# A change to a kernel

A Trainium2 kernel in raw Bass. Each change is traced through the code before it is run; then its result is given, and at the end why.

## The inputs

The reference program's inputs, by name, type and shape:

~~~text
L0_attn_a_x: float32 [16, 512, 128]
L0_attn_a_Wq: float32 [128, 128]
L0_attn_a_Wk: float32 [128, 128]
L0_attn_a_Wv: float32 [128, 128]
L0_attn_b_Wq: float32 [128, 1024]
L0_attn_b_Wk: float32 [128, 1024]
L0_attn_b_Wv: float32 [128, 1024]
L0_attn_b_Wo: float32 [1024, 128]
L0_attn_b_bo: float32 [128]
L0_ffn_centroids: float32 [8, 128]
L0_ffn_gamma: float32 [8, 128]
L0_ffn_beta: float32 [8, 128]
L0_ffn_W1: float32 [8, 512, 128]
L0_ffn_b1: float32 [8, 512]
L0_ffn_W2: float32 [8, 128, 512]
L0_ffn_b2: float32 [8, 128]
L1_attn_a_Wq: float32 [128, 128]
L1_attn_a_Wk: float32 [128, 128]
L1_attn_a_Wv: float32 [128, 128]
L1_attn_a_Wf: float32 [128, 128]
L1_attn_a_g_w: float32 [128]
L1_attn_a_Wo: float32 [128, 128]
L1_attn_b_A: float32 [128, 16, 16]
L1_attn_b_Bp: float32 [128, 16]
L1_attn_b_Cp: float32 [128, 16]
L1_attn_b_Dp: float32 [128]
L1_attn_b_Wg: float32 [128, 128]
L1_attn_b_bg: float32 [128]
L1_attn_b_gamma: float32 [128]
L1_attn_b_beta: float32 [128]
L1_ffn_W_fc: float32 [512, 128]
L1_ffn_ln_w: float32 [512]
L1_ffn_ln_b: float32 [512]
L1_ffn_W_proj: float32 [128, 512]
~~~

## The kernel

This version passes the check below. Parts that the changes do not touch are left out, as marked.

~~~python
import numpy as np
import concourse.bass as bass
from concourse import mybir
from contextlib import ExitStack
F32 = mybir.dt.float32
BF16 = mybir.dt.bfloat16
ALU = mybir.AluOpType
ACT = mybir.ActivationFunctionType
AX = mybir.AxisListType
P = 128
D = 128
NB, S = 16, 512
T = NB * S // P
EPS = 1e-5
# ... lines 15 to 41 left out
        self.ones = sb("ones", [P, P], F32)
# ... lines 43 to 80 left out
class RowNorm:
    def __init__(self, core, ctx, name, slots=2):
        nc = self.nc = core.nc
        self.core, self.slots = core, slots
        sb = lambda n, s: ctx.enter_context(nc.sbuf_tensor(f"{name}_{n}", s, F32))
        sem = lambda n: core.semaphore(f"{name}_{n}")
# ... lines 87 to 143 left out
        for turn in range(turns):
# ... lines 145 to 154 left out
def ternary_ffn(core, name, w_fc, ln_w, ln_b, w_proj, kept, given=None):
    nc, X = core.nc, core.X
    H = w_fc.shape[0]
# ... lines 158 to 161 left out
    with ExitStack() as ctx:
        ctx.callback(core.release_semaphores)
        sb = lambda n, s, d=F32: ctx.enter_context(nc.sbuf_tensor(f"{name}_{n}", s, d))
        pb = lambda n, k=1: ctx.enter_context(nc.psum_tensor(f"{name}_{n}", [P, 512 * k], F32))
        sem = lambda n: core.semaphore(f"{name}_{n}")
# ... lines 167 to 188 left out
        ps_t = [pb(f"ps_t{i}") for i in range(2)]
# ... lines 190 to 195 left out
        gelu_done, shift_done, g_normed, g_turned, gT_ready, projected, added = (
            sem(n) for n in ("gelu_done", "shift_done", "g_normed", "g_turned", "gT_ready", "projected", "added"))
# ... lines 198 to 201 left out
        NORM_X, TURN_X, EXPAND, GELU, STATS_G, NORM_G, CONTRACT, ADD = 2, 3, 4, 5, 6, 9, 10, 11
# ... lines 203 to 212 left out
        with nc.Block() as block:
            @block.sync
            def _(sp):
# ... lines 216 to 224 left out
                for j in range(3) if given else ():
                    sp.wait_ge(added, 16 * (j + 1))
# ... lines 227 to 233 left out
            def _(dve):
                def weights():
# ... lines 236 to 247 left out
                    for k, w in enumerate((wfc, wpj)):
                        flat = w[:].rearrange("p c d -> p (c d)")
# ... lines 250 to 258 left out
                    nc.vector.tensor_copy(offset[:], ps_t[0][:, 0:D]).then_inc(offset_done, 1)
# ... lines 260 to 275 left out
                def variances(k):
# ... lines 277 to 280 left out
                    nc.vector.tensor_scalar(ve[:, r, :], mv[:, r, :, 1], EPS, None, ALU.add).then_inc(var_done, 1)
# ... lines 282 to 286 left out
                def add(t, s):
# ... lines 288 to 290 left out
                    nc.vector.tensor_tensor(xt, ps_y[s][:, 0:D], xt, ALU.add).then_inc(added, 1)
# ... lines 292 to 332 left out
            def _(pe):
                def weights():
                    pe.wait_ge(prep, 2)
                    nc.tensor.matmul(ps_a[0][:, 0:2], core.ones[:], mean_abs[:], start=True, stop=True).then_inc(prep_pe, 1)
# ... lines 337 to 363 left out
                def contract(t, s):
                    pe.wait_ge(gT_ready, t + 1)
                    wait(pe, added, t - 1)
# ... lines 367 to 371 left out
            def _(act):
                def copy_xT(t, s):
                    act.wait_ge(x_turned, t + 1)
                    wait(act, hidden, t - 1)
                    nc.scalar.copy(xnT[:, s, :], ps_a[s][:, 0:P]).then_inc(xT_ready, 1)
# ... lines 377 to 386 left out
                def copy_gT(t, s):
                    act.wait_ge(g_turned, t + 1)
                    wait(act, projected, t - 1)
                    nc.scalar.copy(gT[:, s, :], ps_t[s][:, 0:H]).then_inc(gT_ready, 1)
# ... lines 391 to 397 left out
def expert_ffn(core, name, centroids, gamma, beta, W1, b1, W2, b2):
# ... lines 399 to 401 left out
    E, H = W1.shape[0], W1.shape[1]
    HC, TC = H // P, 4
# ... lines 404 to 410 left out
    APPLY, ADD, ROUTE, SLOT, SEND = 1, 2, 2, 3, 5
    rows = nc.dram_tensor(f"{name}_rows", (E * ROOM + (E - 1) * P, ROW), F32, kind="Internal").ap()
    back = nc.dram_tensor(f"{name}_back", (TOKENS + (2 * E - 1) * P, D), F32, kind="Internal").ap()
    with ExitStack() as ctx:
        ctx.callback(core.release_semaphores)
        sb = lambda n, s, d=F32: ctx.enter_context(nc.sbuf_tensor(f"{name}_{n}", s, d))
        sem = lambda n: core.semaphore(f"{name}_{n}")
        bank = [ctx.enter_context(nc.psum_tensor(f"{name}_bank{i}", [P, 512], F32)) for i in range(8)]
# ... lines 419 to 422 left out
        before, onesb = sb("before", [P, P], BF16), sb("onesb", [P, P], BF16)
# ... lines 424 to 451 left out
        sg = {n: sem(n) for n in names}
# ... lines 453 to 458 left out
        ps_t, ps_h, ps_y = bank[0:2], bank[2:4], bank[6:8]
# ... lines 460 to 462 left out
        turn = lambda i, ring: 16 * (i // ring + 1)
# ... lines 464 to 466 left out
        with nc.Block() as block:
            @block.sync
            def _(sp):
# ... lines 470 to 493 left out
                for i in range(NBLK):
# ... lines 495 to 500 left out
                    if i >= HS:
                        sp.wait_ge(y_out[(i - HS) % OUTS], turn(i - HS, OUTS))
# ... lines 503 to 505 left out
                for r in range(OUTS):
                    last = NBLK - 1 - (NBLK - 1 - r) % OUTS
                    sp.wait_ge(y_out[r], turn(last, OUTS))
# ... lines 509 to 511 left out
            def _(pool):
                ms, io = nc.gpsimd.memset, nc.gpsimd.iota
                ms(before[:], 1.0).then_inc(sg["consts"], 1)
# ... lines 515 to 536 left out
                for s in range(NG + SEND):
                    if s < NG:
                        pool.wait_ge(sg["var_done"], 2 * (s + 1))
                        wait(pool, sg["again_done"], s - 1)
                        flat = lambda m: m[:, s % 2].rearrange("p k c -> p (k c)")
                        nc.gpsimd.tensor_tensor(flat(rr), flat(ve), core.minus_half[:], ALU.pow).then_inc(sg["r_done"], 1)
# ... lines 543 to 549 left out
            def _(pe):
# ... lines 551 to 557 left out
                def turn_weights(k):
                    pe.wait_ge(raw_in[k % 4], turn(k, 4))
# ... lines 560 to 615 left out
                for s in range(NBLK + 3):
                    if s < NBLK:
                        i = s
                        pe.wait_ge(hs_in[i % HS], turn(i, HS))
                        wait(pe, sg["hT_ready"], i - 1)
                        nc.tensor.transpose(ps_t[i % 2][:, 0:P], hs[:, i % HS, 0:D], core.ident[:]).then_inc(sg["h_turned"], 1)
                    if 0 <= s - 1 < NBLK:
# ... lines 623 to 629 left out
                        pe.wait_ge(own_in[i % OWN], turn(i, OWN))
# ... lines 631 to 635 left out
                    if 0 <= s - 3 < NBLK:
# ... lines 637 to 642 left out
                        last.then_inc(sg["y_in"], 1)
            @block.scalar
            def _(act_e):
                act_e.wait_ge(sg["cgb_done"], 1)
                def copy_weights(k):
                    act_e.wait_ge(sg["w_turned"], k + 1)
                    dst = w1T[:, k // 2, :] if k % 2 == 0 else w2T[:, k // 2].rearrange("p c d -> p (c d)")
                    nc.scalar.copy(dst, ps_w[k % 2][:]).then_inc(sg["w_out"], 1)
# ... lines 651 to 653 left out
                def copy_rows(g):
                    act_e.wait_ge(sg["x_turned"], g + 1)
                    wait(act_e, sg["scored"], g - 1)
                    nc.scalar.copy(xnT[:, g % 2, :], ps_x[g % 2][:]).then_inc(sg["xnT_ready"], 1)
# ... lines 658 to 675 left out
                for s in range(NBLK + 2):
                    if s < NBLK:
# ... lines 678 to 680 left out
                        nc.scalar.copy(hT[:, i % 2, :], ps_t[i % 2][:, 0:P]).then_inc(sg["hT_ready"], 1)
                    if s >= 2:
                        i = s - 2
                        act_e.wait_ge(sg["act_done"], i + 1)
                        wait(act_e, sg["y_in"], i - 1)
                        nc.scalar.activation(actT[:, i % 2].rearrange("p c t -> p (c t)"), act[:, i % 2, :], ACT.Relu).then_inc(sg["actT_ready"], 1)
            @block.vector
            def _(dve):
# ... lines 689 to 691 left out
                def stats(g):
# ... lines 693 to 699 left out
                    nc.vector.tensor_scalar(ve[:, r, 0, :], mv[:, r, :, 1], EPS, None, ALU.add).then_inc(sg["var_done"], 1)
                    nc.vector.tensor_scalar(ve[:, r, 1, :], mv[:, r, :, 1], 1.0 + EPS, EPS * EPS, ALU.mult, ALU.add).then_inc(sg["var_done"], 1)
# ... lines 702 to 786 left out
                for s in range(NBLK + 3):
# ... lines 788 to 799 left out
                    if s >= 3:
                        i = s - 3
                        dve.wait_ge(sg["y_in"], i + 1)
                        if i >= OUTS:
                            dve.wait_ge(y_out[i % OUTS], turn(i - OUTS, OUTS))
# ... lines 805 to 839 left out
def channel_ssm(core, name, given):
# ... lines 841 to 855 left out
    with ExitStack() as ctx:
        ctx.callback(core.release_semaphores)
        sb = lambda n, s, d=F32: ctx.enter_context(nc.sbuf_tensor(f"{name}_{n}", s, d))
        pb = lambda n: ctx.enter_context(nc.psum_tensor(f"{name}_{n}", [P, 512], F32))
        sem = lambda n: core.semaphore(f"{name}_{n}")
# ... lines 861 to 874 left out
        sg = {n: sem(n) for n in names}
        LEVELS = 7
        ZEROS = 4
        def need(engine, signal, i, each=1):
            if i >= 0:
                engine.wait_ge(sg[signal], each * (i + 1))
# ... lines 881 to 896 left out
        with nc.Block() as block_:
# ... lines 898 to 912 left out
            def _(act):
# ... lines 914 to 924 left out
                def body(u, l, h, b0, b1, b2, b3, b4):
# ... lines 926 to 939 left out
                    if b2 is not None:
                        need(act, "x_turned", b2)
                        need(act, "z_in", b2 - 2)
                        nc.scalar.copy(xnT[:, b2 % 2, :], ps_x[:]).then_inc(sg["xT_ready"], 1)
# ... lines 944 to 1026 left out
            def _(dve):
# ... lines 1028 to 1046 left out
                def body(u, l, h, b0, b1, b2, b3, b4):
# ... lines 1048 to 1082 left out
                    if b0 is not None:
# ... lines 1084 to 1093 left out
                        nc.vector.tensor_scalar(var[:, b0 % 2, :], mv[:, b0 % 2, :, 1], EPS, None, ALU.add).then_inc(sg["var_done"], 1)
                units(body)
    with ExitStack() as ctx:
        ctx.callback(core.release_semaphores)
        sb = lambda n, s, d=F32: ctx.enter_context(nc.sbuf_tensor(f"{name}_{n}", s, d))
        pb = lambda n: ctx.enter_context(nc.psum_tensor(f"{name}_{n}", [P, 512], F32))
        sem = lambda n: core.semaphore(f"{name}_r_{n}")
# ... lines 1101 to 1108 left out
        x_turned, u_in, y_in, z_in = sem("x_turned"), sem("u_in"), sem("y_in"), sem("z_in")
        x_ready, u_ready, y_ready, z_ready = both("x_ready"), both("u_ready"), both("y_ready"), both("z_ready")
        names = ("beta_added", "parts_done", "mean_done", "var_done", "rs_done", "nb_done", "normed", "scaled", "added")
        sg = {n: sem(n) for n in names}
        COPIES, SUMS = 9, 9
        def need(engine, signal, i, each=1):
            if i >= 0:
                engine.wait_ge(sg[signal], each * (i + 1))
# ... lines 1117 to 1128 left out
        with nc.Block() as block:
            @block.tensor
            def _(pe):
                def turn(g):
                    copied(pe, x_ready, g - 1)
                    for j in range(J):
                        last = nc.tensor.transpose(ps_x[:, j * P:(j + 1) * P], X[:, j * C + g, :], core.ident[:])
                    last.then_inc(x_turned, 1)
# ... lines 1137 to 1151 left out
                def out(g):
                    copied(pe, u_ready, g, COPIES, COPIES - 1)
                    by_chunk = lambda m: m.rearrange("p (b n) -> p b n", n=NCH)
                    nc.tensor.matmul(by_chunk(ps_y[g % 2][:])[:, :, 1:], mats[:, g, OUT, :], by_chunk(uT[:, g % 3, :])[:, :, 0:NCH - 1], start=False, stop=True,
                                     skip_group_check=True).then_inc(y_in, 1)
# ... lines 1157 to 1189 left out
            def evacuate(eng, op, side, k, next_, now, one, two):
                mine = lambda g: g is not None and g % 2 == side
                def copy_u(g, n):
                    eng.wait_ge(u_in, u_count(g, n))
                    if n == 0:
                        if g >= 3:
                            eng.wait_ge(y_in, g - 2)
# ... lines 1197 to 1202 left out
                if mine(two):
                    eng.wait_ge(y_in, two + 1)
# ... lines 1205 to 1211 left out
                if mine(next_):
                    eng.wait_ge(x_turned, next_ + 1)
                    if next_ >= 3:
                        eng.wait_ge(y_in, next_ - 2)
# ... lines 1216 to 1260 left out
            def _(dve):
# ... lines 1262 to 1265 left out
                for i in range(NBT + 3):
# ... lines 1267 to 1271 left out
                    if i < NBT:
# ... lines 1273 to 1280 left out
                        nc.vector.tensor_scalar(var[:, i % 2, :], mv[:, i % 2, :, 1], EPS, None, ALU.add).then_inc(sg["var_done"], 1)
                    if i >= 3:
# ... lines 1283 to 1285 left out
                        nc.vector.tensor_tensor(xb, xb, ys[:, b % 2], ALU.add).then_inc(sg["added"], 1)
# ... lines 1287 to 1292 left out
def gated_slots(core, name, Wq, Wk, Wv, Wf, g_w, Wo, causal_in, go_on_in):
    nc, X = core.nc, core.X
    H, K = 4, 32
    BL = 32
    NBK = S // BL
    TC = S // P
# ... lines 1299 to 1301 left out
    EXPAND = 64
    with ExitStack() as ctx:
        ctx.callback(core.release_semaphores)
        sb = lambda n, s, d=F32: ctx.enter_context(nc.sbuf_tensor(f"{name}_{n}", s, d))
        pb = lambda n, k=1: ctx.enter_context(nc.psum_tensor(f"{name}_{n}", [P, 512 * k], F32))
        sem = lambda n: core.semaphore(f"{name}_{n}")
        w_raw, wT = sb("w_raw", [P, 5, D]), sb("wT", [P, 5, D])
# ... lines 1309 to 1314 left out
        kT, kn, vn = sb("kT", [P, S]), sb("kn", [P, 2, TC, P]), sb("vn", [P, 3, TC, P])
# ... lines 1316 to 1319 left out
        e_mid, carry = sb("e_mid", [P, NBK]), sb("carry", [P, 2, K, NBK])
        am1, am2 = sb("am1", [P, S]), sb("am2", [P, S])
        am1x, am2x = sb("am1x", [P, 4, TC, H, BL]), sb("am2x", [P, 4, TC, H, BL])
        s1, s1T, s2 = sb("s1", [P, K, NBK]), sb("s1T", [P, NBK, K]), sb("s2", [P, K, NBK])
        okT, ok, ex, qv, q2T = (sb(n, [P, S]) for n in ("okT", "ok", "ex", "qv", "q2T"))
        mx, total, inverse = (sb(n, [P, TC * H]) for n in ("mx", "total", "inverse"))
        q2m = sb("q2m", [P, H, S])
        oT, osq = sb("oT", [P, S]), sb("osq", [P, S])
        ovar, ors = sb("ovar", [P, TC]), sb("ors", [P, TC])
        ps_m, ps_q, ps_z, ps_t, ps_a, ps_o1, ps_o2 = (pb(f"ps_{n}") for n in ("m", "q", "z", "t", "a", "o1", "o2"))
        ps_r = ctx.enter_context(nc.psum_tensor(f"{name}_ps_r", [P, K, NBK], F32))
        loaded, prep, zeroed_pool, zeroed_dve, carry_zeroed = sem("loaded"), sem("prep"), sem("zeroed_pool"), sem("zeroed_dve"), sem("carry_zeroed")
        names = ("parts_done", "mean_done", "var_done", "rs_done", "shift_done", "x_normed", "x_turned", "xT_ready",
# ... lines 1333 to 1335 left out
                 "ok_done", "ok_turned", "max_done", "sub_done", "ex_done", "total_done", "inverse_done", "qv_done", "qv_turned", "q2_done",
                 "a2_in", "am2_done", "o2_in", "o_done", "osq_done", "ss_in", "ovar_done", "ors_done", "y_in", "added",
                 "qm_landed", "kx_landed", "vx_landed", "am1x_landed", "q2m_landed", "am2x_landed")
        sg = {n: sem(n) for n in names}
        def need(engine, signal, i, each=1):
            if i >= 0:
                engine.wait_ge(sg[signal], each * (min(i, NB - 1) + 1))
# ... lines 1343 to 1345 left out
        live = lambda i: 0 <= i < NB
# ... lines 1347 to 1349 left out
        flat = lambda m: m.rearrange("p k j -> p (k j)")
        with nc.Block() as block:
            @block.sync
            def _(sp):
# ... lines 1354 to 1366 left out
                def body(i0, i1, i2, i3, i4):
# ... lines 1368 to 1372 left out
                    if live(i2):
                        need(sp, "vn_ready", i2)
                        need(sp, "sumv_in", i4)
                        spread(tiles(vx[:, i2 % 2]), vn[:, i2 % 3].rearrange("p c d -> p (c d)"), "vx_landed")
                    if live(i1):
                        need(sp, "qn_ready", i1)
                        need(sp, "o1_in", i4)
                        spread(qm[:, i1 % 3], qn[:], "qm_landed")
                    if live(i2):
# ... lines 1382 to 1384 left out
                        need(sp, "kn_ready", i2)
                        need(sp, "sumk_in", i3)
                        spread(tiles(kx[:]), kn[:, i2 % 2].rearrange("p c d -> p (c d)"), "kx_landed")
                    if live(i3):
                        need(sp, "q2_done", i3)
                        need(sp, "o2_in", i4)
                        spread(q2m[:], q2T[:], "q2m_landed")
                        need(sp, "am2_done", i3)
                        spread(masked(am2x[:]), am2[:], "am2x_landed")
                steps(body)
            @block.tensor
            def _(pe):
                pe.wait_ge(loaded, 128)
                for n in range(5):
                    last = nc.tensor.transpose((ps_a if n < 4 else ps_t)[:, n % 4 * P:n % 4 * P + P], w_raw[:, n, :], core.ident[:])
                last.then_inc(prep, 1)
                pe.wait_ge(prep, 2)
                def turn(bank, src, signal):
                    for c in range(TC):
                        last = nc.tensor.transpose(bank[:, c * P:(c + 1) * P], src(c), core.ident[:])
                    last.then_inc(sg[signal], 1)
# ... lines 1406 to 1411 left out
                def sums(values, signal):
                    for c in range(TC):
                        for h in range(H):
                            at = slice(h * K, (h + 1) * K)
                            last = nc.tensor.matmul(ps_r[at, :, c * 4:(c + 1) * 4].rearrange("p k j -> p j k"), bn[:, c, at],
                                                    values[:, :, c, at], start=True, stop=True)
                    last.then_inc(sg[signal], 1)
                def inside(out, values, masked):
                    for c in range(TC):
                        for h in range(H):
                            at = slice(h * K, (h + 1) * K)
                            last = nc.tensor.matmul(out[at, c * P:(c + 1) * P], values[:, c, at], masked[:, :, c, h, :],
                                                    start=(c == 0), stop=False, skip_group_check=True)
                    return last
                def before(out, state, queries, signal):
                    for n in range(1, NBK):
                        at = slice(n * BL, (n + 1) * BL)
                        for h in range(H):
                            last = nc.tensor.matmul(out[h * K:(h + 1) * K, at], state(n), queries[:, h, at],
# ... lines 1431 to 1462 stand in the diff
                        need(pe, "qm_landed", i1, EXPAND)
# ... lines 1464 to 1477 stand in the diff
                    if live(i2):
                        need(pe, "b_done", i2)
                        need(pe, "q2_done", i3)
                        need(pe, "kn_ready", i1)
                        turn(ps_t, lambda c: bT[:, i2 % 2, c * P:(c + 1) * P], "b_turned")
                    if live(i0):
                        need(pe, "x_normed", i0)
                        need(pe, "added", i4)
                        need(pe, "kT_ready", i1)
                        turn(ps_m, lambda c: xn[:, c, :], "x_turned")
                    if live(i2):
                        need(pe, "am1x_landed", i2, EXPAND)
                        need(pe, "bn_ready", i2)
                        need(pe, "ok_done", i3)
                        inside(ps_o1, bn, am1x).then_inc(sg["in1_in"], 1)
                    if live(i3):
                        need(pe, "q2m_landed", i3, EXPAND)
                        need(pe, "am1_done", i1)
                        need(pe, "am2_done", i4)
                        scores(bT[:, i3 % 2], q2m, "a2_in")
                    if live(i2):
                        need(pe, "kx_landed", i2, EXPAND)
                        need(pe, "state2_done", i3)
                        sums(kx, "sumk_in")
                    if live(i0):
                        need(pe, "xT_ready", i0)
                        nc.tensor.matmul(ps_m[:], wT[:, 1, :], xT[:], start=True, stop=True).then_inc(sg["k_in"], 1)
                        need(pe, "vn_ready", i1)
                        nc.tensor.matmul(ps_q[:], wT[:, 0, :], xT[:], start=True, stop=True).then_inc(sg["q_in"], 1)
                        need(pe, "kT_ready", i0)
# ... lines 1508 to 1518 stand in the diff
                def body(i0, i1, i2, i3, i4):
                    if live(i1):
                        need(act, "q_in", i1)
                        need(act, "qm_landed", i2, EXPAND)
                        nc.scalar.activation(qn[:], ps_q[:], ACT.Silu).then_inc(sg["qn_ready"], 1)
                    if live(i4):
                        need(act, "o2_in", i4)
                        need(act, "y_in", i4 - 1)
                        need(act, "osq_done", i4 - 1)
                        nc.scalar.activation(oT[:], ps_o2[:], ACT.Silu).then_inc(sg["o_done"], 1)
                    if live(i1):
                        need(act, "k_turned", i1)
                        need(act, "kx_landed", i3, EXPAND)
                        nc.scalar.copy(kn[:, i1 % 2].rearrange("p c d -> p (c d)"), ps_t[:]).then_inc(sg["kn_ready"], 1)
                    if live(i2):
                        need(act, "d_done", i2)
                        need(act, "b_done", i3)
                        need(act, "carry_done", i3)
                        need(act, "q2_done", i4)
                        nc.scalar.activation(sT[:], f[:], ACT.Exp, scale=NORM)
                        nc.scalar.activation(e_mid[:], blocks(gs[:])[:, :, BL // 2 - 1], ACT.Exp, scale=NORM)
                        nc.scalar.activation(ek[:], dk[:], ACT.Exp, scale=NORM)
                        nc.scalar.activation(eqT[:, i2 % 2], dq[:], ACT.Exp, scale=NORM).then_inc(sg["exps_done"], 1)
                    if live(i3):
                        need(act, "sub_done", i3)
                        need(act, "qv_done", i4)
# ... lines 1545 to 1557 left out
                    if live(i2):
                        need(act, "b_turned", i2)
                        need(act, "sumv_in", i3)
                        nc.scalar.copy(bn[:].rearrange("p c d -> p (c d)"), ps_t[:]).then_inc(sg["bn_ready"], 1)
                    if live(i1):
                        need(act, "ze_done", i1)
                        need(act, "f_done", i2)
                        nc.scalar.activation(zl[:], za[:], ACT.Ln, bias=core.ones[:, 0:1]).then_inc(sg["log_done"], 1)
                    if live(i0):
# ... lines 1567 to 1569 left out
                        nc.scalar.copy(xT[:], ps_m[:]).then_inc(sg["xT_ready"], 1)
                    if live(i1):
                        need(act, "v_in", i1)
                        need(act, "o2_in", i4)
                        need(act, "vx_landed", i4, EXPAND)
                        nc.scalar.activation(vn[:, i1 % 3].rearrange("p c d -> p (c d)"), ps_q[:], ACT.Silu).then_inc(sg["vn_ready"], 1)
                    if live(i0):
                        need(act, "k_in", i0)
                        need(act, "a1_in", i1)
                        need(act, "k_turned", i1)
                        nc.scalar.activation(kT[:], ps_m[:], ACT.Silu).then_inc(sg["kT_ready"], 1)
                steps(body)
            @block.gpsimd
            def _(pool):
                def body(i0, i1, i2, i3, i4):
                    if live(i4):
                        need(pool, "o_done", i4)
                        need(pool, "ss_in", i4 - 1)
                        nc.gpsimd.tensor_tensor(osq[:], oT[:], oT[:], ALU.mult).then_inc(sg["osq_done"], 1)
                    if live(i0):
                        need(pool, "var_done", i0)
                        need(pool, "x_normed", i1)
                        need(pool, "shift_done", i1)
                        nc.gpsimd.tensor_tensor(rs[:], var[:], core.minus_half[:, 0:TC], ALU.pow).then_inc(sg["rs_done"], 1)
                    if i0 == 0:
                        nc.gpsimd.memset(qm[:], 0.0).then_inc(zeroed_pool, 1)
                        nc.gpsimd.memset(am1x[:], 0.0).then_inc(zeroed_pool, 1)
                        nc.gpsimd.memset(carry[:], 0.0).then_inc(carry_zeroed, 1)
                    if i2 == 0:
                        pool.wait_ge(carry_zeroed, 1)
                    if live(i2):
                        need(pool, "exps_done", i2)
                        need(pool, "state2_done", i4)
                        nc.gpsimd.tensor_tensor(carry[:, i2 % 2, :, 0:NBK - 1], e_mid[:, 1:].unsqueeze(1).broadcast_to([P, K, NBK - 1]),
                                                blocks(eqT[:, i2 % 2])[:, 0:NBK - 1, BL - 1].unsqueeze(1).broadcast_to([P, K, NBK - 1]), ALU.mult)\
                            .then_inc(sg["carry_done"], 1)
                    if live(i4):
                        need(pool, "ovar_done", i4)
                        need(pool, "added", i4 - 1)
                        nc.gpsimd.tensor_tensor(ors[:], ovar[:], core.minus_half[:, 0:TC], ALU.pow).then_inc(sg["ors_done"], 1)
                steps(body)
            @block.vector
            def _(dve):
                def mask(out, signal):
# ... lines 1614 to 1628 stand in the diff
                        mid = blocks(gs[:])[:, :, BL // 2 - 1:BL // 2].broadcast_to([P, NBK, BL])
                        nc.vector.tensor_tensor(blocks(dk[:]), mid, blocks(gs[:]), ALU.subtract).then_inc(sg["dk_done"], 1)
                        need(dve, "dk_done", i2)
                        nc.vector.tensor_scalar(dq[:], dk[:], -1.0, LIMIT, ALU.mult, ALU.min).then_inc(sg["dq_done"], 1)
                        need(dve, "dq_done", i2)
                        nc.vector.tensor_scalar(dk[:], dk[:], LIMIT, None, ALU.min).then_inc(sg["d_done"], 1)
                    if live(i0):
# ... lines 1636 to 1640 left out
                            nc.vector.bn_aggr(mv[:, c, :], parts[:, c, :]).then_inc(sg["mean_done"], 1)
                        need(dve, "mean_done", i0, TC)
                        need(dve, "rs_done", i1)
                        nc.vector.tensor_scalar(var[:], mv[:, :, 1], EPS, None, ALU.add).then_inc(sg["var_done"], 1)
                    if live(i3):
# ... lines 1646 to 1655 stand in the diff
                        nc.vector.tensor_copy(wT[:, 0:4, :].rearrange("p n d -> p (n d)"), ps_a[:])
                        nc.vector.tensor_scalar(wT[:, 4, :], ps_t[:, 0:P], gw[:], None, ALU.mult).then_inc(prep, 1)
                    if live(i0):
                        need(dve, "rs_done", i0)
                        need(dve, "x_normed", i1)
                        nc.vector.scalar_tensor_tensor(shift[:], mv[:, :, 0], -1.0, rs[:], ALU.mult, ALU.mult).then_inc(sg["shift_done"], 1)
                    if live(i3):
                        need(dve, "ok_turned", i3)
                        nc.vector.tensor_reduce(mx[:], heads(ps_t[:]), AX.X, ALU.max).then_inc(sg["max_done"], 1)
# ... lines 1665 to 1670 stand in the diff
                        need(dve, "s_done", i2)
                        need(dve, "a2_in", i4)
                        nc.vector.tensor_tensor(bT[:, i2 % 2], sT[:], ek[:], ALU.mult).then_inc(sg["b_done"], 1)
                    if live(i3):
                        need(dve, "ex_done", i3)
# ... lines 1676 to 1679 left out
                        need(dve, "qv_turned", i4)
                        nc.vector.tensor_tensor(heads(qv[:]), heads(ex[:]), wide(inverse[:]), ALU.mult).then_inc(sg["qv_done"], 1)
                        need(dve, "qv_turned", i3)
                        need(dve, "q2m_landed", i4, EXPAND)
                        nc.vector.tensor_tensor(q2T[:], ps_t[:], eqT[:, i3 % 2], ALU.mult).then_inc(sg["q2_done"], 1)
                    if live(i4):
                        need(dve, "y_in", i4)
                        need(dve, "ors_done", i4)
                        for c in range(TC):
                            xc = X[:, i4 * TC + c, :]
                            last = nc.vector.scalar_tensor_tensor(xc, ps_m[:, c * P:(c + 1) * P], ors[:, c:c + 1], xc, ALU.mult, ALU.add)
                        last.then_inc(sg["added"], 1)
                    if live(i1):
                        need(dve, "a1_in", i1)
                        need(dve, "am1x_landed", i2, EXPAND)
                        mask(am1[:], "am1_done")
# ... lines 1696 to 1705 stand in the diff
                        nc.vector.scalar_tensor_tensor(f[:], ps_z[:], 0.0, zl[:], ALU.min, ALU.subtract).then_inc(sg["f_done"], 1)
                        need(dve, "f_done", i1)
                        nc.vector.tensor_tensor_scan(gs[:], go_on[:], f[:], 0.0, ALU.mult, ALU.add).then_inc(sg["g_done"], 1)
                    if i0 == 0:
                        nc.vector.memset(kx[:], 0.0).then_inc(zeroed_dve, 1)
                        nc.vector.memset(vx[:], 0.0).then_inc(zeroed_dve, 1)
                    if i1 == 0:
                        nc.vector.memset(q2m[:], 0.0).then_inc(zeroed_dve, 1)
                        nc.vector.memset(am2x[:], 0.0).then_inc(zeroed_dve, 1)
# ... lines 1715 to 1718 left out
def chunk_attention(core, name, x, Wq, Wk, Wv):
# ... lines 1720 to 1729 left out
    RING = 4
# ... lines 1731 to 1739 left out
    for step in range(NHALF + LAST):
        for u in range(NS):
# ... lines 1742 to 1746 left out
            if u % 2 == 0:
                if u // 2 == AT_TURN and 0 <= step - TURN < NHALF:
                    s_use["turn", step - TURN] = len(s_owner)
# ... lines 1750 to 1756 left out
    with ExitStack() as ctx:
        ctx.callback(core.release_semaphores)
        sb = lambda n, s, d=F32: ctx.enter_context(nc.sbuf_tensor(f"{name}_{n}", s, d))
        pb = lambda n, k=1: ctx.enter_context(nc.psum_tensor(f"{name}_{n}", [P, 512 * k], F32))
        sem = lambda n: core.semaphore(f"{name}_{n}")
        norm = RowNorm(core, ctx, f"{name}_n", 2)
        w_raw, wT = sb("w_raw", [P, 3, D]), sb("wT", [P, 3, D])
# ... lines 1764 to 1788 left out
        sg = {n: sem(n) for n in names}
# ... lines 1790 to 1794 left out
        with nc.Block() as block:
# ... lines 1796 to 1951 left out
            def _(act):
                def front_part(u, h):
                    if u == AT_X:
                        n = p_use["x", h]
                        act.wait_ge(sg["filled"], n + 1)
                        nc.scalar.copy(xT[:], ps_p[n % NP][:, 0:HT]).then_inc(sg["drained"], 1)
                    if u == AT_QK:
# ... lines 1959 to 1961 left out
                        nc.scalar.copy(qk[:], ps_p[n % NP][:]).then_inc(sg["drained"], 1)
                    if u == AT_V:
# ... lines 1964 to 1967 left out
                        nc.scalar.copy(vst[:, h % VRING, :, :, 0:DK], ps_p[n % NP][:, 0:HT].rearrange("p (a k d) -> p a k d", a=NC, k=4)).then_inc(sg["drained"], 1)
# ... lines 1969 to 1982 left out
                for ring in range(0, VRING, 3):
                    at = vst[:, ring:ring + 3, :, :, DK].rearrange("p r a k -> p (r a k)")
                    nc.scalar.copy(at, core.ones[:, 0:1].broadcast_to([P, 3 * NC * 4])).then_inc(v_set, 1)
# ... lines 1986 to 2048 left out
        with nc.Block() as block:
# ... lines 2050 to 2082 left out
            def _(pe):
                pe.wait_ge(dv, NB + 3)
                nc.tensor.matmul(ps_o[:, 0:2 * NB], core.ones[:], sq[:].rearrange("p b s -> p (b s)"), start=True, stop=True).then_inc(pw, 1)
# ... lines 2086 to 2091 left out
def rope_attention(core, name, Wq, Wk, Wv, Wo, bo, cos_in, sin_in):
# ... lines 2093 to 2097 left out
    TC = S // P
# ... lines 2099 to 2101 left out
    RING, PROB, VRING = 4, 3, 3
    FILLS = 5
    with ExitStack() as ctx:
        ctx.callback(core.release_semaphores)
        sb = lambda n, s, d=F32: ctx.enter_context(nc.sbuf_tensor(f"{name}_{n}", s, d))
        pb = lambda n, k=1: ctx.enter_context(nc.psum_tensor(f"{name}_{n}", [P, 512 * k], F32))
        sem = lambda n: core.semaphore(f"{name}_{n}")
# ... lines 2109 to 2124 left out
        oT = sb("oT", [P, RING, S])
        ps_r, ps_o = pb("ps_r"), pb("ps_o")
        ps_s = [pb(f"ps_s{i}", 2) for i in range(2)]
        ps_t = [pb(f"ps_t{i}") for i in range(2)]
# ... lines 2129 to 2132 left out
        sg = {n: sem(n) for n in names}
# ... lines 2134 to 2155 left out
        with nc.Block() as block:
# ... lines 2157 to 2216 left out
            def _(pe):
# ... lines 2218 to 2220 left out
                def turn(i, n):
                    f = FILLS * n + i
                    if i == 0:
                        pe.wait_ge(sg["divided"], TC * (n + 1))
                    wait(pe, sg["probT_act" if f % 2 else "probT_dve"], f // 2)
                    for k, (head, kt, c) in enumerate(tiles(i)):
                        last = nc.tensor.transpose(ps_t[f % 2][:, k * P:(k + 1) * P], prob[:, n % PROB, c, head, kt * P:(kt + 1) * P], core.ident[:])
                    last.then_inc(sg["p_turned"], 1)
                def project(j, k):
                    b = k // NQ
                    if j < 4:
                        if j == 0:
                            pe.wait_ge(sg["xT_ready"], b + 1)
                            wait(pe, sg["v_ready"], 2 * k)
                            wait(pe, sg["added"], k - OUT)
                        else:
                            pe.wait_ge(sg["multiplied"], 8 * k + 2 * j)
                        nc.tensor.matmul(ps_r[:], w[:, j // 2, j % 2, k % NQ, :], xT[:, b % 2, :], start=True, stop=True).then_inc(sg["qk_in"], 1)
# ... lines 2239 to 2247 left out
                def project_out(q, front):
                    pe.wait_ge(sg["oT_ready"], 2 * (q + 1))
                    wait(pe, sg["v_ready"], 2 * min(q + OUT + 1, QUADS))
                    wait(pe, sg["added"], q)
# ... lines 2252 to 2256 left out
                    last.then_inc(sg["y_in"], 1)
                def turn_rows(b, out):
                    pe.wait_ge(sg["x_normed"], TC * (b + 1))
                    wait(pe, sg["v_ready"], 2 * NQ * b)
                    if out is not None:
                        pe.wait_ge(sg["added"], out + 1)
# ... lines 2263 to 2314 left out
            def _(act):
# ... lines 2316 to 2321 left out
                def body(j, t, s, front, score, value, out, batch):
                    for i in fills(t) if value is not None else ():
                        f = FILLS * value + i
                        if f % 2 == 1:
                            act.wait_ge(sg["p_turned"], f + 1)
                            wait(act, sg["pv_done"], TC * (value - 1) + used(i))
                            nc.scalar.copy(probT[:, i, :], ps_t[1][:]).then_inc(sg["probT_act"], 1)
                    done = s - VALUE - 1
                    if t == 0 and 0 <= done < PAIRS:
                        act.wait_ge(sg["pv_done"], TC * (done + 1))
                        wait(act, sg["y_in"], done // 2 - 1)
                        nc.scalar.copy(oT[:, done % RING, :], ps_o[:]).then_inc(sg["oT_ready"], 1)
                    if front is not None and j in (4, 5):
                        act.wait_ge(sg["v_in"], 2 * front + j - 3)
                        wait(act, sg["pv_done"], 2 * TC * (front - VRING + 1))
                        nc.scalar.copy(v[:, front % VRING, 2 * (j - 4):2 * (j - 3), :].rearrange("p c d -> p (c d)"), ps_r[:]).then_inc(sg["v_ready"], 1)
                    if batch is not None and j == 7:
                        act.wait_ge(sg["x_turned"], batch + 1)
                        wait(act, sg["v_in"], 2 * NQ * (batch - 1))
                        nc.scalar.copy(xT[:, batch % 2, :], ps_r[:]).then_inc(sg["xT_ready"], 1)
# ... lines 2342 to 2353 left out
            def _(dve):
# ... lines 2355 to 2360 left out
                def body(j, t, s, front, score, value, out, batch):
                    for i in fills(t) if value is not None else ():
                        f = FILLS * value + i
                        if f % 2 == 0:
                            dve.wait_ge(sg["p_turned"], f + 1)
                            wait(dve, sg["pv_done"], TC * (value - 1) + used(i))
                            nc.vector.tensor_copy(probT[:, i, :], ps_t[0][:]).then_inc(sg["probT_dve"], 1)
                    if score is not None and t == 2:
                        minima(t, score)
                    if front is not None and j < 4:
# ... lines 2371 to 2374 left out
                        nc.vector.tensor_tensor(first, ps_r[:], cos[:], ALU.mult).then_inc(sg["multiplied"], 1)
                        nc.vector.tensor_tensor(second, ps_r[:], sin[:], ALU.mult).then_inc(sg["multiplied"], 1)
# ... lines 2377 to 2385 left out
                    if batch is not None and j < TC:
# ... lines 2387 to 2389 left out
                        if j == TC - 1:
                            dve.wait_ge(sg["mean_done"], TC * (batch + 1))
                            nc.vector.tensor_scalar(var[:], mv[:, :, 1], EPS, None, ALU.add).then_inc(sg["var_done"], 1)
# ... lines 2393 to 2398 left out
                    if out is not None and j == 6:
                        b = out // NQ
                        dve.wait_ge(sg["y_in"], out + 1)
                        dve.wait_ge(sg["x_biased"], b + 1)
                        wait(dve, sg["added"], out)
                        xb = X[:, b * TC:(b + 1) * TC, :].rearrange("p c d -> p (c d)")
                        nc.vector.tensor_tensor(xb, ps_r[:], xb, ALU.add).then_inc(sg["added"], 1)
# ... lines 2406 to 2408 left out
        core = Core(nc, ctx)
# ... lines 2410 to 2420 left out
        core.X = given.rows2
# ... lines 2422 to 2444 left out
~~~

## The check

Each version is built for the chip and then run in the instruction-level simulator with its race detector on. The run must end, and the outputs must be finite and agree with the reference within bounds. A version can fail by a data race, a semaphore race, a deadlock, NaN or inf, wrong values, a read of memory that it has not written, or a refusal by the build. The simulator fills memory that was never written with NaN and refuses most reads of bytes that still belong to an earlier tile.

## Change 1, to the kernel above

~~~diff
--- before.py
+++ after.py
@@ -1431,32 +1431,22 @@
                                                     start=False, stop=True, skip_group_check=True)
                     last.then_inc(sg[signal], 1)
                 def body(i0, i1, i2, i3, i4):
-                    if live(i4):
-                        need(pe, "state2_done", i4)
-                        before(ps_o2, lambda n: s2[:, :, n - 1], q2m, "o2_in")
                     if live(i3):
                         need(pe, "s1T_done", i3)
                         before(ps_o1, lambda n: s1T[:, n - 1, :], qm[:, i3 % 3], "o1_in")
                     if live(i4):
-                        need(pe, "osq_done", i4)
-                        need(pe, "kn_ready", i1)
-                        need(pe, "bn_ready", i3)
-                        for c in range(TC):
-                            last = nc.tensor.matmul(ps_t[:, c:c + 1], osq[:, c * P:(c + 1) * P], core.ones[:, 0:1], start=True, stop=True)
-                        last.then_inc(sg["ss_in"], 1)
+                        need(pe, "am2x_landed", i4, EXPAND)
+                        need(pe, "vn_ready", i4)
+                        need(pe, "o_done", i4 - 1)
+                        inside(ps_o2, vn[:, i4 % 3], am2x)
                     if live(i3):
                         need(pe, "ok_done", i3)
-                        need(pe, "ovar_done", i4)
                         need(pe, "kn_ready", i1)
                         need(pe, "bn_ready", i3)
                         turn(ps_t, lambda c: okT[:, c * P:(c + 1) * P], "ok_turned")
                     if live(i4):
-                        need(pe, "o_done", i4)
-                        need(pe, "kT_ready", i1)
-                        need(pe, "added", i4 - 1)
-                        for c in range(TC):
-                            last = nc.tensor.matmul(ps_m[:, c * P:(c + 1) * P], oT[:, c * P:(c + 1) * P], wT[:, 4, :], start=True, stop=True)
-                        last.then_inc(sg["y_in"], 1)
+                        need(pe, "state2_done", i4)
+                        before(ps_o2, lambda n: s2[:, :, n - 1], q2m, "o2_in")
                     if live(i1):
                         need(pe, "f_done", i2)
                         nc.tensor.matmul(ps_z[:], wT[:, 3, :], xT[:], start=True, stop=True).then_inc(sg["z_in"], 1)
@@ -1464,14 +1454,28 @@
                         need(pe, "am2_done", i4)
                         need(pe, "am1_done", i2)
                         scores(kT, qm[:, i1 % 3], "a1_in")
+                    if live(i4):
+                        need(pe, "osq_done", i4)
+                        need(pe, "qn_ready", i1)
+                        need(pe, "vn_ready", i2)
+                        for c in range(TC):
+                            last = nc.tensor.matmul(ps_q[:, c:c + 1], osq[:, c * P:(c + 1) * P], core.ones[:, 0:1], start=True, stop=True)
+                        last.then_inc(sg["ss_in"], 1)
+                        need(pe, "o_done", i4)
+                        need(pe, "kT_ready", i1)
+                        need(pe, "added", i4 - 1)
+                        for c in range(TC):
+                            last = nc.tensor.matmul(ps_m[:, c * P:(c + 1) * P], oT[:, c * P:(c + 1) * P], wT[:, 4, :], start=True, stop=True)
+                        last.then_inc(sg["y_in"], 1)
                     if live(i3):
+                        need(pe, "qv_done", i3)
+                        turn(ps_t, lambda c: qv[:, c * P:(c + 1) * P], "qv_turned")
                         need(pe, "vx_landed", i3, EXPAND)
                         need(pe, "state1_done", i3)
                         sums(vx[:, i3 % 2], "sumv_in")
-                        need(pe, "qv_done", i3)
-                        turn(ps_t, lambda c: qv[:, c * P:(c + 1) * P], "qv_turned")
                     if live(i1):
                         need(pe, "qn_ready", i1)
+                        need(pe, "ovar_done", i4)
                         for c in range(TC):
                             last = nc.tensor.matmul(ps_q[:, c * P:(c + 1) * P], xT[:, c * P:(c + 1) * P], wT[:, 2, :], start=True, stop=True)
                         last.then_inc(sg["v_in"], 1)
@@ -1508,11 +1512,6 @@
                         need(pe, "bn_ready", i2)
                         need(pe, "kn_ready", i1)
                         turn(ps_t, lambda c: kT[:, c * P:(c + 1) * P], "k_turned")
-                    if live(i3):
-                        need(pe, "am2x_landed", i3, EXPAND)
-                        need(pe, "vn_ready", i3)
-                        need(pe, "o_done", i4)
-                        inside(ps_o2, vn[:, i3 % 3], am2x)
                 steps(body)
             @block.scalar
             def _(act):
@@ -1614,15 +1613,6 @@
                     nc.vector.tensor_tensor(heads(out), heads(ps_a[:]), causal[:].unsqueeze(1).broadcast_to([P, TC * H, BL]), ALU.mult)\
                         .then_inc(sg[signal], 1)
                 def body(i0, i1, i2, i3, i4):
-                    if live(i3):
-                        decay = flat(carry[:, i3 % 2])
-                        need(dve, "sumk_in", i3)
-                        need(dve, "carry_done", i3)
-                        need(dve, "s1T_done", i4)
-                        nc.vector.tensor_tensor_scan(flat(s1[:]), flat(ps_r[:]), decay, 0.0, ALU.add, ALU.mult).then_inc(sg["state1_done"], 1)
-                        need(dve, "state1_done", i3)
-                        need(dve, "o1_in", i4)
-                        nc.vector.transpose(s1T[:], s1[:].rearrange("p k j -> p j k")).then_inc(sg["s1T_done"], 1)
                     if live(i2):
                         need(dve, "g_done", i2)
                         need(dve, "exps_done", i3)
@@ -1646,10 +1636,6 @@
                         need(dve, "o1_in", i3)
                         need(dve, "ok_turned", i4)
                         nc.vector.tensor_tensor(okT[:], ps_o1[:], eqT[:, i3 % 2], ALU.mult).then_inc(sg["ok_done"], 1)
-                    if live(i4):
-                        need(dve, "ss_in", i4)
-                        need(dve, "ors_done", i4 - 1)
-                        nc.vector.tensor_scalar(ovar[:], ps_t[:, 0:TC], 1.0 / D, EPS, ALU.mult, ALU.add).then_inc(sg["ovar_done"], 1)
                     if i0 == 0:
                         dve.wait_ge(loaded, 128)
                         dve.wait_ge(prep, 1)
@@ -1665,6 +1651,10 @@
                         need(dve, "max_done", i3)
                         need(dve, "ex_done", i4)
                         nc.vector.tensor_tensor(heads(ok[:]), heads(ps_t[:]), wide(mx[:]), ALU.subtract).then_inc(sg["sub_done"], 1)
+                    if live(i4):
+                        need(dve, "ss_in", i4)
+                        need(dve, "ors_done", i4 - 1)
+                        nc.vector.tensor_scalar(ovar[:], ps_q[:, 0:TC], 1.0 / D, EPS, ALU.mult, ALU.add).then_inc(sg["ovar_done"], 1)
                     if live(i2):
                         need(dve, "exps_done", i2)
                         nc.vector.tensor_scalar(sT[:], sT[:], -1.0, 1.0, ALU.mult, ALU.add).then_inc(sg["s_done"], 1)
@@ -1696,10 +1686,18 @@
                     if live(i3):
                         need(dve, "sumv_in", i3)
                         need(dve, "o2_in", i4)
-                        nc.vector.tensor_tensor_scan(flat(s2[:]), flat(ps_r[:]), decay, 0.0, ALU.add, ALU.mult).then_inc(sg["state2_done"], 1)
+                        nc.vector.tensor_tensor_scan(flat(s2[:]), flat(ps_r[:]), flat(carry[:, i3 % 2]), 0.0, ALU.add, ALU.mult).then_inc(sg["state2_done"], 1)
                         need(dve, "a2_in", i3)
                         need(dve, "am2x_landed", i4, EXPAND)
                         mask(am2[:], "am2_done")
+                    if live(i2):
+                        need(dve, "sumk_in", i2)
+                        need(dve, "carry_done", i2)
+                        need(dve, "s1T_done", i3)
+                        nc.vector.tensor_tensor_scan(flat(s1[:]), flat(ps_r[:]), flat(carry[:, i2 % 2]), 0.0, ALU.add, ALU.mult).then_inc(sg["state1_done"], 1)
+                        need(dve, "state1_done", i2)
+                        need(dve, "o1_in", i3)
+                        nc.vector.transpose(s1T[:], s1[:].rearrange("p k j -> p j k")).then_inc(sg["s1T_done"], 1)
                     if live(i1):
                         need(dve, "log_done", i1)
                         need(dve, "exps_done", i2)
~~~

### Trace

1. The hunks, in order, all inside `gated_slots`.
- PE hunk 1: for i4, `before(ps_o2, ...)` leaves the top of the body. `inside(ps_o2, vn[:, i4 % 3], am2x)` now comes after `o1_in`, then the `okT` turn into `ps_t` (its `ovar_done` wait removed), then `before(ps_o2, ...)` with `o2_in`. The `ss_in` and `y_in` blocks leave this place.
- PE hunk 2: `ss_in` (now into `ps_q`) and `y_in` (`ps_m`) follow the `a1_in` scores. `qv_turned` goes ahead of `sumv_in`. The v projection gains a wait on `ovar_done` i4.
- PE hunk 3: the i3 `inside(ps_o2, ...)` at the end of the body is removed.
- DVE hunk 1: the `s1` scan and `s1T` transpose for i3 are removed from the top.
- DVE hunks 2 and 3: `ovar` moves later and reads `ps_q[:, 0:TC]`.
- DVE hunk 4: the `s2` scan spells out `flat(carry[:, i3 % 2])`; the `s1` scan and transpose now run for i2 near the end.
- The scalar, gpsimd and sync bodies are untouched.

2. Who guards `am2x` and `vn` now that `inside` runs a step later? Take batch 0, with i4 = 0 at step 4. `am2x` for batch 0 landed after `am2_done` 1 in step 3. SP overwrites it for i3 = 1 only past `need(sp, "o2_in", i4)`, value 1. That increment sits on the last `before` matmul, behind `inside` on PE, and the Trainium skill (the TensorE page) states that matmuls start and complete in program order. `vn[:, 0]` is rewritten by ACT for i1 = 3, slot 3 % 3 = 0, behind `need(act, "o2_in", i4)`. Both buffers are held.

3. Does the accumulation in `ps_o2` stay whole? `inside` has `start=(c == 0)`, so it opens the bank for its 32-partition head groups, and `before` adds with `start=False`. The prior reader is `oT`, covered by `need(pe, "o_done", i4 - 1)`. The pair is adjacent except for transposes into `ps_t`, which is another bank. This closes.

4. `ps_r` and `s1`: step 3 has i3 = 0. `sumk_in` for 0 came in step 2, and the scan for i2 = 0 gave `state1_done` 1 in step 2. In step 3 `sumv_in` waits for `state1_done` 1, the `s2` scan gives `state2_done` 1, and then `sumk` for i2 = 1 waits for `state2_done` 1. The scan for 1 waits `sumk_in` 2 and `s1T_done` 1; the transpose waits `o1_in` 1, issued first in PE's step 3. The bank alternates properly.

5. `carry`: the scan for i2 waits `carry_done` i2, and pool's rewrite of the same slot waits for `state2_done` i4, whose scan comes after `s1`'s scan of that batch on DVE. It is also ordered through `state1_done` before `sumv_in`. Closed.

6. `ps_q` as a home for the sum of squares: at step 4 it holds q of batch 3. The write waits `qn_ready` i1 (the Silu read) and `vn_ready` i2 (the earlier v read). DVE's `ovar` read precedes the v matmul, which waits `ovar_done` i4. Four fp32 columns in one bank are legal, and VectorE may read PSUM.

7. `q2m`: SP's write for i3 waits `o2_in` i4, after the `before` for i4. The a2 scores wait `q2m_landed` i3. Ordered.

8. Now the order of waits between PE and ACT, since `o2_in` moved down. PE at step 4 (i1 = 3, i3 = 1, i4 = 0) issues:
 - `need(pe, "s1T_done", i3)`, then `o1_in` 2;
 - `inside` behind `am2x_landed`, `vn_ready` and `o_done` i4 - 1 (−1, no wait);
 - `need(pe, "ok_done", i3)`, `need(pe, "kn_ready", i1)`, which wants `kn_ready` >= 4, then the `okT` turn;
 - only after that `before(..., "o2_in")`, which raises `o2_in` to 1.

9. Who raises `kn_ready` to 4? Its only printed increment is ACT's `nc.scalar.copy(kn[:, i1 % 2]...)`, once per live i1. Through step 3 it has run for i1 = 0, 1, 2, so the value is 3. In step 4 ACT's body runs in text order:
 - `qn` for i1 = 3, behind `q_in` 4 (issued by PE in step 3) and `qm_landed` for i2;
 - `if live(i4)`: `need(act, "o2_in", i4)`, wanting `o2_in` >= 1, then the `oT` Silu;
 - only then `need(act, "k_turned", i1)` and the `kn` copy.

10. Can ACT get past `o2_in` >= 1 some other way? Batch 0's `o2_in` is incremented only by `before(ps_o2, ...)` for i4 = 0, and that sits in PE's stream behind the `kn_ready` >= 4 wait. PE holds at `kn_ready` = 3 and ACT holds at `o2_in` = 0. The wait in front of the `oT` activation belongs to the ACT queue, which the Trainium skill (the PSUM page) calls strict FIFO, so the later `kn` copy cannot overtake it. In the old body `o2_in` was the first thing PE did for i4, ahead of every `kn_ready` i1 wait, and so ACT could always move on to `kn`.

11. Does the index mapping matter, since the lines defining `steps` are left out? The rings agree with successive offsets: `vn` of three slots guarded by i1 against i4, and `eqT` of two guarded by i2 against i4. The cycle needs only a trip with i1, i3 and i4 live together, and 16 batches provide many.

12. Is step 4 reached without an earlier stop? In step 3 i4 is not live, so ACT goes from `qn` straight to `kn`, PE's `okT` turn passes, and DVE gives `am1_done` before the a2 scores and `state2_done` before `sumk`. SP sends `kx` for i2 after `sumk_in` i3, already made in step 2. No circle appears there.

13. Weighing: steps 2 to 7 find the accesses they examine ordered. Steps 8 to 10 give a two-engine cycle independent of timing, first met when i4 = 0: PE awaits `kn_ready` 4 and ACT awaits `o2_in` 1. DVE, SP and pool then run dry behind them. The forecast is a hang at the fifth trip.

Verdict before the run: it deadlocks (chance of passing: 3 in 100).

### Result

The version deadlocked.

~~~text
DeadlockException: Deadlock detected!
simulate(): machine quiescent with 7 timeline(s) still parked — deadlock:
  Core 0: ACT waits for PE, PE waits for ACT.
  Core 0: ACT is stuck at I-57795 (Activation, kernel.py:1527): gsa_o2_in (Sem158) is 0 and must be >= 1. PE I-53487 (Matmult, kernel.py:1430) would add 1, but comes 64 instructions after I-53422, where PE is stuck; 15 more instructions would add to it.
  Core 0: PE is stuck at I-53422 (EventSemaphore, just before kernel.py:1404): gsa_kn_ready (Sem122) is 3 and must be >= 4. ACT I-57798 (TensorCopy, kernel.py:1531) would add 1, but comes 2 instructions after I-57795, where ACT is stuck; 12 more instructions would add to it.
  Core 0: DVE is stuck at I-58845 (EventSemaphore, just before kernel.py:1647): gsa_rs_done (Sem109) is 4 and must be >= 5. PL I-58483 (TensorTensor, kernel.py:1592) would add 1, but comes 2 instructions after I-58479, where PL is stuck; 11 more instructions would add to it.
  Core 0: SP is stuck at I-52532 (EventSemaphore, just before kernel.py:1364): gsa_q2_done (Sem155) is 1 and must be >= 2. DVE I-58868 (TensorTensor, kernel.py:1674) would add 1, but comes 14 instructions after I-58845, where DVE is stuck; 14 more instructions would add to it.
  Core 0: PL is stuck at I-58479 (TensorTensor, kernel.py:1587): gsa_o_done (Sem159) is 0 and must be >= 1. ACT I-57795 (Activation, kernel.py:1527) would add 1, but ACT is stuck at it; 15 more instructions would add to it.
~~~

## Trying a fix

Steps 8 to 10 found this: `gsa_kn_ready` is 3 of 4 for PE, `gsa_o2_in` 0 of 1 for ACT. The `before` block placed below the `okT` turn is the fault. A repair must raise `o2_in` ahead of PE's `kn_ready` wait; moving it up leaves ACT untouched.

~~~diff
--- before.py
+++ after.py
@@ -1440,4 +1440,6 @@
                         need(pe, "o_done", i4 - 1)
                         inside(ps_o2, vn[:, i4 % 3], am2x)
+                        need(pe, "state2_done", i4)
+                        before(ps_o2, lambda n: s2[:, :, n - 1], q2m, "o2_in")
                     if live(i3):
                         need(pe, "ok_done", i3)
@@ -1445,7 +1447,4 @@
                         need(pe, "bn_ready", i3)
                         turn(ps_t, lambda c: okT[:, c * P:(c + 1) * P], "ok_turned")
-                    if live(i4):
-                        need(pe, "state2_done", i4)
-                        before(ps_o2, lambda n: s2[:, :, n - 1], q2m, "o2_in")
                     if live(i1):
                         need(pe, "f_done", i2)
~~~

All waits ahead of `o2_in` now rest on earlier trips: `am2x_landed`, `vn_ready`, `o_done` i4 - 1 and `state2_done`; `s1T_done` i3 does too. ACT can then reach the `kn` copy, and PE the `okT` turn. The `ps_o2` group stays whole, and `o2_in` still follows every read of `vn`, `am2x`, `q2m` and `s2`. Left-out waits, or a race first reachable at the fifth trip, remain the risk; it looks small. Chance of passing: 88 in 100.

The patched version passed the check.

The pass confirms that `o2_in` raised ahead of PE's `kn_ready` wait lets every trip end with correct values; the patched version was not run on a chip. The patch cures the fault. It gives up one part of the change, the `okT` turn between `inside` and `before`, so that turn now queues behind `before`. The "must" before the patch is too strict: moving ACT's `kn` copy ahead of its `oT` block would also cut this cycle; it was not tried here.

## Why change 1 failed

The deciding rule, from the code and the message, is that each engine's wait sits ahead of the increment that the other needs. Before the change, `before` came ahead of PE's `kn_ready` waits in the body, so ACT's `oT` block could precede the `kn` copy safely. A chip would hang too: the Trainium skill's PSUM page gives ScalarE a strict FIFO and has matmuls run in program order (not run).

The trace in hindsight. The forecast of a deadlock was right. Steps 8 to 10 decided it, and they hold. Step 11 leans on the left-out `steps` and infers the offsets from ring sizes; the counter values in the message agree with it. The result confirms step 12's claim that the earlier trips run through, and step 13's that DVE, SP and pool only queue up behind.

The orderings argued in steps 2 to 7 are not settled by the stopped run for batches it never reached. The patched version keeps those accesses, with `before` directly after `inside`, and passes the check.

To carry over. When an increment is moved down one engine's program, list the waits it now stands behind. For each, check in the engine that must satisfy it whether the increment needed comes after a wait on the moved one, directly or through waits in other engines.
